# Output tail on the scalar engine: per-half waiting on the expert-row gathers, and a tidier semaphore list

A Trainium2 kernel in raw Bass, reviewed for correctness before it was run.

## The reference

~~~python
import numpy as np
import jax
import jax.numpy as jnp
def _softmax(x, axis=-1):
    return jax.nn.softmax(x, axis=axis)
def _gelu(x):
    return jax.nn.gelu(x, approximate=True)
def _silu(x):
    return jax.nn.silu(x)
def _sigmoid(x):
    return jax.nn.sigmoid(x)
def _layernorm(x, axis=-1, eps=1e-05):
    m = jnp.mean(x, axis=axis, keepdims=True)
    v = jnp.var(x, axis=axis, keepdims=True)
    return (x - m) / jnp.sqrt(v + eps)
def _scatter_add(tgt, idx, src, axis=0):
    return tgt.at[idx].add(src)
def _segment_sum(src, seg, n):
    return jax.ops.segment_sum(src, seg, n)
kernel_name = 'mk_recurrent_d1_jaxref_r8_1c6bea'
def setup_inputs(seed: int=0):
    np.random.seed(seed)
    _w = jnp.asarray
    def _L0_attn_setup():
        import jax, jax.numpy as jnp
        import numpy as np
        B, S, D = (2, 256, 256)
        H = 16
        HD = D // H
        key = jax.random.key(seed)
        k1, k2, k3, k4, k5 = jax.random.split(key, 5)
        x = jax.random.normal(k1, (B, S, D), dtype=jnp.bfloat16)
        W_qkv = (jax.random.normal(k2, (D, 3 * D), dtype=jnp.float32) * (1.0 / np.sqrt(D))).astype(jnp.bfloat16)
        b_qkv = (jax.random.normal(k3, (3 * D,), dtype=jnp.float32) * 0.02).astype(jnp.bfloat16)
        W_out = (jax.random.normal(k4, (D, D), dtype=jnp.float32) * (1.0 / np.sqrt(D))).astype(jnp.bfloat16)
        b_out = (jax.random.normal(k5, (D,), dtype=jnp.float32) * 0.02).astype(jnp.bfloat16)
        return {'x': x, 'W_qkv': W_qkv, 'b_qkv': b_qkv, 'W_out': W_out, 'b_out': b_out}
    _L0_attn_in = _L0_attn_setup()
    def _L0_ffn_setup():
        import jax, jax.numpy as jnp
        import numpy as np
        HIDDEN = 256
        NUM_EXPERTS = 32
        TOP_K = 4
        MOE_INTER = 96
        GROUP = 2
        NUM_CHUNK = NUM_EXPERTS // GROUP
        CHUNK_INTER = 128
        SMALL_SCALE = 0.05
        def _routing(x2d, gate_w):
            logits = x2d @ gate_w.T
            rw = jax.nn.softmax(logits.astype(jnp.float32), axis=-1)
            scores = jax.nn.sigmoid(logits.astype(jnp.float32))
            _, sel = jax.lax.top_k(scores, TOP_K)
            w = jnp.take_along_axis(rw, sel, axis=-1)
            w = w / w.sum(axis=-1, keepdims=True)
            return (w.astype(x2d.dtype), sel)
        def _moe(x2d, Wg, Wu, Wd, cw):
            g = jnp.einsum('th,ehi->eti', x2d, Wg)
            u = jnp.einsum('th,ehi->eti', x2d, Wu)
            a = jax.nn.silu(g) * u * cw.T[:, :, None]
            return jnp.einsum('eti,eih->th', a, Wd)
        key = jax.random.key(seed)
        ks = jax.random.split(key, 8)
        s = 0.02
        B, S = (2, 256)
        return {'hidden_states': jax.random.normal(ks[0], (B, S, HIDDEN), jnp.float32), 'gate_w': jax.random.normal(ks[1], (NUM_EXPERTS, HIDDEN), jnp.float32) * s, 'Wg': jax.random.normal(ks[2], (NUM_EXPERTS, HIDDEN, MOE_INTER), jnp.float32) * s, 'Wu': jax.random.normal(ks[3], (NUM_EXPERTS, HIDDEN, MOE_INTER), jnp.float32) * s, 'Wd': jax.random.normal(ks[4], (NUM_EXPERTS, MOE_INTER, HIDDEN), jnp.float32) * s, 'cWg': jax.random.normal(ks[5], (NUM_CHUNK, HIDDEN, CHUNK_INTER), jnp.float32) * s, 'cWu': jax.random.normal(ks[6], (NUM_CHUNK, HIDDEN, CHUNK_INTER), jnp.float32) * s, 'cWd': jax.random.normal(ks[7], (NUM_CHUNK, CHUNK_INTER, HIDDEN), jnp.float32) * s}
    _L0_ffn_in = _L0_ffn_setup()
    _d = {'L0_attn_x': _L0_attn_in['x'], 'L0_attn_W_qkv': _L0_attn_in['W_qkv'], 'L0_attn_b_qkv': _L0_attn_in['b_qkv'], 'L0_attn_W_out': _L0_attn_in['W_out'], 'L0_attn_b_out': _L0_attn_in['b_out'], 'L0_ffn_gate_w': _L0_ffn_in['gate_w'], 'L0_ffn_Wg': _L0_ffn_in['Wg'], 'L0_ffn_Wu': _L0_ffn_in['Wu'], 'L0_ffn_Wd': _L0_ffn_in['Wd'], 'L0_ffn_cWg': _L0_ffn_in['cWg'], 'L0_ffn_cWu': _L0_ffn_in['cWu'], 'L0_ffn_cWd': _L0_ffn_in['cWd']}
    _x0 = _d['L0_attn_x']
    _d['L0_attn_x'] = jax.random.normal(jax.random.fold_in(jax.random.key(seed), 1), (2, 2048, 256), dtype=_x0.dtype)
    del _x0
    return _d
def reference(L0_attn_x, L0_attn_W_qkv, L0_attn_b_qkv, L0_attn_W_out, L0_attn_b_out, L0_ffn_gate_w, L0_ffn_Wg, L0_ffn_Wu, L0_ffn_Wd, L0_ffn_cWg, L0_ffn_cWu, L0_ffn_cWd):
    def _L0_attn_ref(x, W_qkv, b_qkv, W_out, b_out):
        import jax, jax.numpy as jnp
        import numpy as np
        B, S, D = (2, 256, 256)
        H = 16
        HD = D // H
        n_batch, n_tokens, _ = x.shape
        qkv = x @ W_qkv + b_qkv
        q, k, v = jnp.split(qkv, 3, axis=-1)
        q_h = q.reshape(n_batch, n_tokens, H, HD).transpose(0, 2, 1, 3)
        k_h = k.reshape(n_batch, n_tokens, H, HD).transpose(0, 2, 1, 3)
        v_h = v.reshape(n_batch, n_tokens, H, HD).transpose(0, 2, 1, 3)
        scale = jnp.asarray(np.sqrt(HD), dtype=x.dtype)
        coef = jnp.einsum('bhqd,bhkd->bhqk', q_h, k_h) / scale
        causal = jnp.tril(jnp.ones((n_tokens, n_tokens), dtype=bool))
        coef = jnp.where(causal[None, None], coef, jnp.asarray(-jnp.inf, dtype=coef.dtype))
        attn = jax.nn.softmax(coef, axis=-1)
        att_h = jnp.einsum('bhqk,bhkd->bhqd', attn, v_h)
        att = att_h.transpose(0, 2, 1, 3).reshape(n_batch, n_tokens, D)
        return att @ W_out + b_out
    def _L0_ffn_ref(hidden_states, gate_w, Wg, Wu, Wd, cWg, cWu, cWd):
        import jax, jax.numpy as jnp
        import numpy as np
        HIDDEN = 256
        NUM_EXPERTS = 32
        TOP_K = 4
        MOE_INTER = 96
        GROUP = 2
        NUM_CHUNK = NUM_EXPERTS // GROUP
        CHUNK_INTER = 128
        SMALL_SCALE = 0.05
        def _routing(x2d, gate_w):
            logits = x2d @ gate_w.T
            rw = jax.nn.softmax(logits.astype(jnp.float32), axis=-1)
            scores = jax.nn.sigmoid(logits.astype(jnp.float32))
            _, sel = jax.lax.top_k(scores, TOP_K)
            w = jnp.take_along_axis(rw, sel, axis=-1)
            w = w / w.sum(axis=-1, keepdims=True)
            return (w.astype(x2d.dtype), sel)
        def _moe(x2d, Wg, Wu, Wd, cw):
            g = jnp.einsum('th,ehi->eti', x2d, Wg)
            u = jnp.einsum('th,ehi->eti', x2d, Wu)
            a = jax.nn.silu(g) * u * cw.T[:, :, None]
            return jnp.einsum('eti,eih->th', a, Wd)
        B, S, H = hidden_states.shape
        T = B * S
        x = hidden_states.reshape(T, H)
        w, sel = _routing(x, gate_w)
        rows = jnp.arange(T)[:, None]
        cw_large = jnp.zeros((T, NUM_EXPERTS), x.dtype).at[rows, sel].add(w)
        cw_small = jnp.zeros((T, NUM_CHUNK), x.dtype).at[rows, sel // GROUP].add(w)
        large = _moe(x, Wg, Wu, Wd, cw_large)
        small = _moe(x, cWg, cWu, cWd, cw_small)
        return (large + SMALL_SCALE * small).reshape(B, S, H)
    x = L0_attn_x
    xn = _layernorm(x, axis=-1)
    s = _L0_attn_ref(xn, L0_attn_W_qkv, L0_attn_b_qkv, L0_attn_W_out, L0_attn_b_out)
    g = _silu(_L0_ffn_ref(xn, L0_ffn_gate_w, L0_ffn_Wg, L0_ffn_Wu, L0_ffn_Wd, L0_ffn_cWg, L0_ffn_cWu, L0_ffn_cWd))
    x = x + s * g
    return x
_drawn_inputs = setup_inputs
def setup_inputs(seed=0):
    import zlib
    import numpy as np
    out = dict(_drawn_inputs(seed))
    spreads = {}
    factors = {'L0_attn_W_qkv': 8.0,
     'L0_attn_b_qkv': 8.0,
     'L0_attn_W_out': 8.0,
     'L0_attn_b_out': 182.469,
     'L0_ffn_gate_w': 8.0,
     'L0_ffn_Wg': 8.0,
     'L0_ffn_Wu': 8.0,
     'L0_ffn_Wd': 8.0,
     'L0_ffn_cWg': 8.0,
     'L0_ffn_cWu': 8.0,
     'L0_ffn_cWd': 8.0}
    for name, (base, spread) in spreads.items():
        noise = np.random.default_rng([zlib.crc32(name.encode()), seed]).standard_normal(out[name].shape)
        drawn = base * np.exp(spread * noise) if base else spread * noise
        out[name] = jnp.asarray(drawn.astype(out[name].dtype))
    for name, factor in factors.items():
        out[name] = (out[name] * factor).astype(out[name].dtype)
    return out
~~~

## The kernel before

This version passed the check below.

Parts that the change does not touch are left out, as marked.

~~~python
import concourse.bass as bass
from concourse import mybir
from contextlib import ExitStack
def gated_attention_moe_kernel(
    nc: bass.Bass,
    x: bass.AP,
    w_qkv: bass.AP,
    bias_qk: bass.AP,
    bias_v: bass.AP,
    w_out: bass.AP,
    bias_out: bass.AP,
    gate_wt: bass.AP,
    wg: bass.AP,
    wu: bass.AP,
    wd: bass.AP,
    cwg: bass.AP,
    cwu: bass.AP,
    cwd: bass.AP,
    out: bass.AP,
):
    fp32 = mybir.dt.float32
    bf16 = mybir.dt.bfloat16
    u32 = mybir.dt.uint32
    i32 = mybir.dt.int32
    ALU = mybir.AluOpType
    ACT = mybir.ActivationFunctionType
    AX = mybir.AxisListType
    ds = bass.ds
    P = 128
    TOK, D = x.shape
    NT = TOK // P
    B = 2
    NQ = NT // B
    S = TOK // B
    H, HD = 16, 16
    HG = P // HD
    NG = H // HG
    E, _, IL = wg.shape
    C, _, IS = cwg.shape
    PER_CHUNK = E // C
    K = 4
    KC = D // P
    IT = IL + IS
    SMALL = 0.05
    EPS_BF16 = 1.00135803e-05
    TILES = TOK * K // P + E
    ROWS = (TILES + 2) * P
    PAY = D + 4
    NEG = -1.0e30
    CK = 1024
    V1 = HD + 1
    PAIRS = B * H // 2
    ALONE, STARTS, FULL, ENDS = range(4)
    EDGES = 10, 10
    with_tile = [[], list(range(NQ - EDGES[0], NQ)), [p for p in range(NQ) if p not in (NQ // 2 - 1, NQ - 1)],
                 list(range(EDGES[1]))]
    FULLS = (TILES - sum(EDGES)) // len(with_tile[FULL])
    BEFORE = (PAIRS - FULLS - 2) // 2
# ... lines 59 to 68 left out
    ORDER = list(range(1, NQ, 2)) + list(range(NQ - 2, -1, -2))
    UNITS = [(hh, i) for hh in range(2) for i in ORDER]
    NU = len(UNITS)
    OG = NQ // 2
# ... lines 73 to 78 left out
    CPS = first_chunk[-1]
# ... lines 80 to 85 left out
    sorted_rows = nc.dram_tensor("sorted_rows", [ROWS, PAY], bf16, kind="Internal").ap()
    expert_rows = nc.dram_tensor("expert_rows", [TILES * P, D], fp32, kind="Internal").ap()
    qk_dram = nc.dram_tensor("qk_dram", [B * NG, P, 2 * S], bf16, kind="Internal").ap()
    att_dram = nc.dram_tensor("att_dram", [PAIRS, P, NQ * 2 * HD], bf16, kind="Internal").ap()
    ctx = ExitStack()
    with ctx:
        def sb(name, shape, dt):
            return ctx.enter_context(nc.sbuf_tensor(name, shape, dt))
        def pb(name, shape, dt):
            return ctx.enter_context(nc.psum_tensor(name, shape, dt))
        def sem(name):
            return ctx.enter_context(nc.semaphore(name))
# ... lines 98 to 113 left out
        EE = NT * E
# ... lines 115 to 117 left out
        LATE = -(-o_x // D)
# ... lines 119 to 141 left out
        slot_f = routed(K, NT).rearrange("p (k t) -> p k t", k=K)
        y_flat = down[:, 0:NT * D]
        y_all = y_flat.rearrange("p (t d) -> p t d", t=NT)
        att_all = down[:, NT * D:NT * D + PAIRS * NQ * HD].bitcast(bf16).rearrange("p (m n) -> p m n", m=PAIRS)
        assert NT * D + PAIRS * NQ * HD <= (E + C) * D
        att_flat = work[:, 0:NT * D]
        att_rows = att_flat.rearrange("p (t d) -> p t d", t=NT)
        y_tanh = [work[:, NT * D + n * 4 * D:NT * D + (n + 1) * 4 * D].bitcast(fp32) for n in range(2)]
        o_last = NT * D + 8 * D
        att_t, s_round, s_biased = [[work[:, o_last + (2 * n + i) * 2 * D:o_last + (2 * n + i + 1) * 2 * D]
                                     for i in range(2)] for n in range(3)]
        assert o_last + 12 * D <= 9 * S
# ... lines 154 to 176 left out
        exp_first = sb("exp_first", [P, 1], bf16)
        std_b = sb("std_b", [P, NT], bf16)
        inv_std = sb("inv_std", [P, NT], fp32)
        row_max = sb("row_max", [P, NT], fp32)
        idx_f = sb("idx_f", [P, K, NT], fp32)
        chunk_f = sb("chunk_f", [P, K, NT], fp32)
        prob = sb("prob", [P, K, NT], fp32)
        prob_sum = sb("prob_sum", [P, NT], fp32)
        pair_b = sb("pair_b", [P, K, NT], bf16)
        pair_w = sb("pair_w", [P, K, NT], fp32)
        both_w = sb("both_w", [P, K, NT], fp32)
        both_b = sb("both_b", [P, K, NT], bf16)
        same = sb("same", [P, NT], fp32)
        tmp_s = sb("tmp_s", [P, NT], fp32)
        cnt_i = sb("cnt_i", [P, E], i32)
        cum = [sb(f"cum{n}", [P, E], fp32) for n in range(2)]
        tiles_of = sb("tiles_of", [P, E], fp32)
        first_row = sb("first_row", [P, E], fp32)
        owner_cmp = sb("owner_cmp", [P, 2, E], fp32)
        owner_f = sb("owner_f", [P, 2], fp32)
        owner_i = sb("owner_i", [P, 2], i32)
        owner_row = sb("owner_row", [1, 2 * P], i32)
        slot = sb("slot", [P, K, NT], u32)
        slot_now = sb("slot_now", [P, NT], u32)
        rows_in = sb("rows_in", [P, 2, PAY], bf16)
        rows_t = sb("rows_t", [P, KC, P], fp32)
        tanh_g = sb("tanh_g", [P, IT], fp32)
        silu_g = sb("silu_g", [P, IT], fp32)
        hidden = sb("hidden", [P, 2, P], fp32)
        hidden_t = sb("hidden_t", [P, 2, P], fp32)
        rows_out = sb("rows_out", [P, 2, D], fp32)
        top = sb("top", [P, 4, 2], bf16)
        inv_sum = sb("inv_sum", [P, 2, OG], fp32)
        att_sb = sb("att_sb", [P, NQ // 2, 2, 2, HD], bf16)
        ps_s = [pb(f"ps_s{n}", [P, CK], fp32) for n in range(2)]
        ps_t = [pb(f"ps_t{n}", [P, CK], bf16) for n in range(2)]
        ps_o = pb("ps_o", [P, 512], fp32)
        ps_f = pb("ps_f", [P, 512], fp32)
        ps_h = ps_o[:, 2 * P:4 * P]
        assert OG * V1 <= 2 * P
        ps_ft = ps_f[:, 0:P].bitcast(bf16)
        proj_bank = [ps_o, ps_f]
        x_loaded, consts_loaded = [sem(f"x_loaded{n}") for n in range(4)], sem("consts_loaded")
        up_loaded, down_loaded = sem("up_loaded"), sem("down_loaded")
        zero_filled, consts_made = sem("zero_filled"), sem("consts_made")
        dve_step, act_step, pool_step = sem("dve_step"), sem("act_step"), sem("pool_step")
        pool_mark, sp_mark, dve_mark, act_mark = sem("pool_mark"), sem("sp_mark"), sem("dve_mark"), sem("act_mark")
        var_ready, std_ready, xn_ready = sem("var_ready"), sem("std_ready"), sem("xn_ready")
        exp_ready, xt_copied_dve = sem("exp_ready"), sem("xt_copied_dve")
        centred, inv_std_ready, xn_ready_act = sem("centred"), sem("inv_std_ready"), sem("xn_ready_act")
        split_ready, xt_turned, xt_copied = sem("split_ready"), sem("xt_turned"), sem("xt_copied")
        logits_done, exp_neg_done = sem("logits_done"), sem("exp_neg_done")
        logits_shifted, exp_done = sem("logits_shifted"), sem("exp_done")
        chosen_ready, ranks_done = sem("chosen_ready"), sem("ranks_done")
        slots_ready, owners_ready, owners_loaded = sem("slots_ready"), sem("owners_ready"), sem("owners_loaded")
        scattered, router_over = [sem("scattered0"), sem("scattered1")], sem("router_over")
        proj_done, proj_read = sem("proj_done"), sem("proj_read")
        v_rounded, v_biased = sem("v_rounded"), sem("v_biased")
        qk_staged, qk_stored = sem("qk_staged"), [sem("qk_stored0"), sem("qk_stored1")]
        head_loaded = [sem("head_loaded0"), sem("head_loaded1")]
        top_found = sem("top_found")
        scores_done, scores_copied, rounded, max_taken = (
            sem("scores_done"), sem("scores_copied"), sem("rounded"), sem("max_taken"))
        turned, exps_done, pv_done = sem("turned"), sem("exps_done"), sem("pv_done")
        o_read, inv_done, att_stored = sem("o_read"), sem("inv_done"), sem("att_stored")
        rows_loaded = [sem(f"rows_loaded{n}") for n in range(2)]
        rows_stored = [sem(f"rows_stored{n}") for n in range(2)]
        rows_turned, rows_copied, up_done, tanh_done = sem("rows_turned"), sem("rows_copied"), sem("up_done"), sem("tanh_done")
        silu_done, hidden_done = sem("silu_done"), sem("hidden_done")
        hidden_turned, hidden_copied, down_done, rows_copied_out = (
            sem("hidden_turned"), sem("hidden_copied"), sem("down_done"), sem("rows_copied_out"))
        att_sorted = sem("att_sorted")
        att_loaded, over = [sem("att_loaded0"), sem("att_loaded1")], sem("over")
        gathered = [sem("gathered0"), sem("gathered1")]
        x_reloaded, out_stored = sem("x_reloaded"), sem("out_stored")
        att_turned, att_copied, s_projected, s_rounded = sem("att_turned"), sem("att_copied"), sem("s_projected"), sem("s_rounded")
        s_biased_done, y_tanh_done, y_silu_done = sem("s_biased_done"), sem("y_tanh_done"), sem("y_silu_done")
        gated_done, res_done = sem("gated_done"), sem("res_done")
        block = ctx.enter_context(nc.Block())
        XG = 4
        NH = NT // 2
        ACT_TILES = [t for t in range(NT) if t % 4 == 3]
        DVE_COPIES = (5, 7)
        CONSTS = 6
        TG = CK // P
        NX = NT * KC // TG
        QB = 512
        NP_V = NT // 2
        RANKS_AT = 4
        MADE = 15
        @block.sync
        def _(sp):
# ... lines 269 to 284 left out
            EARLY_UPS = 2
            def load_up(kc, half):
                for dst, pair, n in ((up_large, (wg, wu), E), (up_small, (cwg, cwu), C)):
                    sp.dma_start(dst[:, kc, :].rearrange("p (e h i) -> p e h i", e=n, h=2)[:, :, half, :],
                                 pair[half][:, kc * P:(kc + 1) * P, :].rearrange("e p i -> p e i"))\
                      .then_inc(up_loaded, 16)
            for n in range(EARLY_UPS):
# ... lines 292 to 299 left out
            def load_head(it, hh):
                for rows, at_ in ((q_head, 0), (k_head, S)):
                    sp.dma_start(rows[hh][0:HD, :],
                                 heads[ds(it * 2 + hh, 1), :, at_:at_ + S].rearrange("a p n -> (a p) n"))\
                      .then_inc(head_loaded[hh], 16)
            def next_head(it, hh):
                sp.wait_ge(scores_done, count(it, CPS, first_chunk[NQ * (hh + 1)]))
                load_head(it + 1, hh)
            def store_outputs(it):
                sp.wait_ge(o_read, count(it, 4, 4))
                sp.dma_start(att_dram[ds(it, 1), :, :].rearrange("a p n -> (a p) n"),
                             att_sb[:, :, :, :, :].rearrange("p a b c d -> p (a b c d)")).then_inc(att_stored, 16)
            sp.sem_inc(att_stored, 16)
            for hh in range(2):
                load_head(0, hh)
# ... lines 315 to 326 left out
            for seg in SEGMENTS:
# ... lines 328 to 330 left out
                if kind == STARTS:
                    sp.wait_ge(router_over, 1)
                    for par in range(2):
                        sp.sem_inc(rows_stored[par], 16)
                        sp.dma_start(rows_in[:, par, :], sorted_rows[par * P:(par + 1) * P, :])\
                          .then_inc(rows_loaded[par], 16)
                    sp.dma_start(down_large[0:IL, 0:LATE * D].rearrange("p (e d) -> p e d", e=LATE),
                                 wd[0:LATE, :, :].rearrange("e i d -> i e d")).then_inc(down_loaded, 16)
                with sp.Fori(max(first, 1), end) as it:
                    second_half = [p for p in with_tile[kind] if p >= NQ // 2]
                    for p in with_tile[kind]:
# ... lines 342 to 344 left out
                        sp.wait_ge(hidden_done, t * 2 + 2)
                        sp.dma_start(rows_in[:, ring, :], sorted_rows[ds((t + 2) * P, P), :])\
                          .then_inc(rows_loaded[ring], 16)
                        sp.wait_ge(rows_copied_out, t + 1)
                        sp.dma_start(expert_rows[ds(t * P, P), :], rows_out[:, ring, :])\
                          .then_inc(rows_stored[ring], 16)
                    if kind == ENDS:
                        for par in range(2):
                            sp.wait_ge(rows_loaded[par], 16 * (TILES // 2 + 1))
                            sp.wait_ge(rows_stored[par], 16 * (TILES // 2 + 1))
                        sp.sem_inc(over, 1)
                    if not second_half:
                        next_head(it, 0)
                    next_head(it, 1)
                    store_outputs(it)
            half = PAIRS // B
            def load_outputs(b):
                sp.dma_start(att_all[:, b * half:(b + 1) * half, :],
                             att_dram[b * half:(b + 1) * half, :, :].rearrange("m p n -> p m n"))\
                  .then_inc(att_loaded[b], 16)
            sp.wait_ge(att_stored, 16 * (SEGMENTS[-1][1] + 1))
            load_outputs(0)
            with sp.Fori(SEGMENTS[-1][1], PAIRS - 1) as it:
                for hh in range(2):
                    next_head(it, hh)
                store_outputs(it)
            sp.sem_inc(head_loaded[0], 32)
            store_outputs(PAIRS - 1)
            sp.wait_ge(att_stored, 16 * (PAIRS + 1))
            load_outputs(1)
            sp.wait_ge(pv_done, NU * PAIRS + NU)
            for n in range(XG):
                t = NT // XG
                sp.dma_start(x_again[:, n * t * D:(n + 1) * t * D].rearrange("p (t d) -> p t d", t=t),
                             x[n * t * P:(n + 1) * t * P, :].rearrange("(t p) d -> p t d", p=P)).then_inc(x_reloaded, 16)
            with sp.Fori(0, NT // 2) as m:
                sp.wait_ge(res_done, m + 1)
                sp.sem_inc(sp_mark, 1)
                sp.dma_start(out[ds(m * 2 * P, 2 * P), :].rearrange("(t p) d -> p t d", p=P),
                             y_flat[:, ds(m * 2 * D, 2 * D)].rearrange("p (t d) -> p t d", t=2)).then_inc(out_stored, 16)
            sp.wait_ge(out_stored, 16 * (NT // 2))
        @block.gpsimd
        def _(pool):
# ... lines 388 to 418 left out
            def scatter(k):
                for half in range(2):
                    mine = slice(half * NH, (half + 1) * NH)
                    if not isinstance(k, int):
                        pool.wait_ge(scattered[half], k * (16 * NH))
                        pool.sem_inc(pool_mark, 1)
                    pool.tensor_copy(slot_now[:, mine], slot[:, ds(k, 1), mine].rearrange("p a t -> p (a t)"))\
                        .then_inc(pool_step, 1)
                    pool.tensor_copy(pay_f[:, mine, D // 2:D // 2 + 2],
                                     pay_w[:, ds(k, 1), mine, :].rearrange("p a t w -> p (a t) w")).then_inc(pool_step, 1)
                    pool.wait_ge(pool_step, k * 4 + (half + 1) * 2)
                    pool.sem_inc(pool_mark, 1)
                    for t in range(NT)[mine]:
                        pool.indirect_dma_start(sorted_rows, bass.IndirectOffsetOnAxis(ap=slot_now[:, t:t + 1], axis=0),
                                                pay[:, t, :], None).then_inc(scattered[half], 16)
            scatter(0)
            with pool.Fori(1, K) as k:
                scatter(k)
            for half in range(2):
                pool.wait_ge(scattered[half], K * 16 * NH)
            pool.sem_inc(router_over, 1)
            pool.wait_ge(over, 1)
            for t in range(NT):
                pool.indirect_dma_start(y_all[:, t, :], None, expert_rows,
                                        bass.IndirectOffsetOnAxis(ap=slot[:, 0, t:t + 1], axis=0))\
                    .then_inc(gathered[t // NH], 16)
            with pool.Fori(1, K) as k:
                for half in range(2):
                    mine = slice(half * NH, (half + 1) * NH)
                    pool.wait_ge(gathered[half], k * (16 * NH))
                    pool.sem_inc(pool_mark, 1)
                    pool.tensor_copy(slot_now[:, mine], slot[:, ds(k, 1), mine].rearrange("p a t -> p (a t)"))\
                        .then_inc(pool_step, 1)
                    pool.wait_ge(pool_step, k * 2 + (4 * K - 1 + half))
                    pool.sem_inc(pool_mark, 1)
                    for t in range(NT)[mine]:
                        pool.indirect_dma_start(y_all[:, t, :], None, expert_rows,
                                                bass.IndirectOffsetOnAxis(ap=slot_now[:, t:t + 1], axis=0),
                                                compute_op=ALU.add).then_inc(gathered[half], 16)
            pool.wait_ge(x_reloaded, 16 * XG)
            with pool.Fori(0, NT // 2) as m:
                pool.wait_ge(gated_done, m + 3)
                pool.sem_inc(pool_mark, 1)
                y = y_flat[:, ds(m * 2 * D, 2 * D)]
                pool.tensor_tensor(y, y, x_again[:, ds(m * 2 * D, 2 * D)], ALU.add).then_inc(res_done, 1)
        @block.scalar
        def _(act):
# ... lines 466 to 472 left out
            for n, t in enumerate(ACT_TILES):
                act.wait_ge(centred, n + 1)
                act.activation(pay[:, t, 0:D], x_sb[:, t, :], ACT.Identity, scale=inv_std[:, t:t + 1])\
                   .then_inc(xn_ready_act, 1)
            for n in range(NX):
# ... lines 478 to 480 left out
                act.activation(xnt[:, :, n * 4 * P:(n + 1) * 4 * P],
                               ps_t[n % 2][:, :].rearrange("p (c t) -> p c t", c=KC), ACT.Copy).then_inc(xt_copied, 1)
            act.wait_ge(logits_done, 1)
            act.activation(r_a, ps_s[0][:, :].rearrange("p (t e) -> p t e", t=NT), ACT.Exp, scale=-1.0)\
               .then_inc(exp_neg_done, 1)
            act.wait_ge(logits_shifted, 1)
            act.activation(r_b, r_b, ACT.Exp).then_inc(exp_done, 1)
            for n in range(NP_V):
                act.wait_ge(proj_done, n + 1)
                if n >= 2:
                    act.wait_ge(v_biased, 2 * (n - 1))
                act.activation(v_round[n % 2], proj_bank[n % 2][:, :], ACT.Copy).then_inc(v_rounded, 1)
            act.wait_ge(split_ready, 1)
            for n in range(B * NG * 2):
                if n >= 2:
                    act.wait_ge(qk_stored[n % 2], 16 * (n // 2))
                for c in range(S // QB):
                    m = NP_V + n * (S // QB) + c
                    act.wait_ge(proj_done, m + 1)
                    act.activation(stage[n % 2][:, c * QB:(c + 1) * QB], proj_bank[m % 2][:, :], ACT.Copy)\
                       .then_inc(proj_read, 1)
                act.wait_ge(proj_read, (n + 1) * (S // QB))
                g, w = (n // 2) % NG, n % 2
                act.activation(stage[n % 2], stage[n % 2], ACT.Identity,
                               bias=bqk_f[:, 2 * g + w:2 * g + w + 1]).then_inc(qk_staged, 1)
            act.sem_inc(exps_done, CPS)
            def turned_out(t):
                act.wait_ge(hidden_turned, t + 1)
                act.activation(hidden_t[:, :, :], ps_h.rearrange("p (c t) -> p c t", c=2), ACT.Copy)\
                   .then_inc(hidden_copied, 1)
                tokens_out(t + 1)
            def tokens_out(t):
                act.wait_ge(rows_turned, t + 1)
                act.activation(rows_t[:, :, :], ps_ft.rearrange("p (c t) -> p c t", c=KC), ACT.Copy)\
                   .then_inc(rows_copied, 1)
            def tanh_of_gate(t):
                act.wait_ge(up_done, t + 1)
                act.activation(tanh_g[:, :], ps_f[:, 0:IT], ACT.Tanh, scale=0.5).then_inc(tanh_done, 1)
            def result_out(t, ring, stores):
                act.wait_ge(down_done, t + 1)
                act.wait_ge(rows_stored[ring], stores * 16)
                act.activation(rows_out[:, ring, :], ps_h, ACT.Copy).then_inc(rows_copied_out, 1)
            def copy_scores(it, u):
                for n, (a, w) in enumerate(chunks(UNITS[u][1])):
                    c = first_chunk[u] + n
                    if by_act[c]:
                        act.wait_ge(scores_done, count(it, CPS, c + 1))
                        act.activation(score[u % 3][:, a:a + w], ps_s[c % 2][:, 0:w], ACT.Copy)\
                           .then_inc(scores_copied, 1)
            def attention_step(it, seg):
                kind = seg[0]
                for u, (hh, i) in enumerate(UNITS):
                    act.wait_ge(pv_done, count(it, NU, u - 1))
                    for n, (a, w) in enumerate(chunks(i)):
                        c = first_chunk[u] + n
                        act.wait_ge(turned, count(it, CPS, c + 1))
                        act.activation(probs_t[u % 2][:, a:a + w], ps_t[c % 2][:, 0:w], ACT.Exp, scale=HD ** -0.5)\
                           .then_inc(exps_done, 1)
                    if u + 2 < NU:
                        copy_scores(it, u + 2)
                    if kind == STARTS and u < 2 * with_tile[kind][0]:
                        if u == 2 * with_tile[kind][0] - 4:
                            tokens_out(0)
                        elif u == 2 * with_tile[kind][0] - 2:
                            tanh_of_gate(0)
                        elif u == 2 * with_tile[kind][0] - 1:
                            turned_out(0)
                    if u // 2 in with_tile[kind]:
                        t, ring, pair = row_tile(seg, it, u // 2)
                        if u % 2 == 0:
                            tanh_of_gate(t + 1)
                            result_out(t, ring, pair(0) + 1)
                        else:
                            turned_out(t + 1)
            for seg in SEGMENTS:
                with act.Fori(seg[1], seg[2]) as it:
                    attention_step(it, seg)
            act.wait_ge(pv_done, NU * PAIRS + NU)
            for half in range(2):
                act.wait_ge(gathered[half], 16 * NH * K)
            act.sem_inc(s_rounded, 2)
            with act.Fori(0, NT // 4) as w:
                for par in range(2):
                    act.wait_ge(y_silu_done, w * 2 + par + 1)
                    act.activation(y_tanh[par], y_flat[:, ds((w * 2 + par) * 2 * D, 2 * D)], ACT.Tanh, scale=0.5)\
                       .then_inc(y_tanh_done, 1)
                for par in range(2):
                    act.wait_ge(att_turned, w * 2 + par + 1)
                    act.activation(att_t[par], ps_t[par][:, 0:2 * D], ACT.Copy).then_inc(att_copied, 1)
                for par in range(2):
                    act.wait_ge(s_projected, w * 2 + par + 1)
                    act.wait_ge(s_biased_done, w * 2 + par + 1)
                    act.activation(s_round[par], proj_bank[par][:, :], ACT.Copy).then_inc(s_rounded, 1)
        @block.vector
        def _(dve):
            steps = [0]
            def step(ins):
                steps[0] += 1
                ins.then_inc(dve_step, 1)
                dve.wait_ge(dve_step, steps[0])
            def group(*ins):
                for i in ins:
                    steps[0] += 1
                    i.then_inc(dve_step, 1)
                dve.wait_ge(dve_step, steps[0])
            for t in range(NT):
                if t % (NT // XG) == 0:
                    dve.wait_ge(x_loaded[t // (NT // XG)], 16)
                steps[0] += 1
                dve.bn_stats(stats[:, t, :], x_sb[:, t, :]).then_inc(dve_step, 1)
            dve.wait_ge(dve_step, steps[0])
            for t in range(NT):
                steps[0] += 1
                dve.bn_aggr(moments[:, t, :], stats[:, t, :]).then_inc(dve_step, 1)
            dve.wait_ge(dve_step, steps[0])
            group(dve.tensor_copy(mean_b[:, :], moments[:, :, 0]), dve.tensor_copy(var_b[:, :], moments[:, :, 1]))
            step(dve.tensor_copy(mean_f[:, :], mean_b[:, :]))
            step(dve.tensor_scalar(neg_mean[:, :], mean_f[:, :], -1.0, None, ALU.mult))
            dve.tensor_scalar(var_b[:, :], var_b[:, :], EPS_BF16, None, ALU.add).then_inc(var_ready, 1)
            dve.wait_ge(consts_loaded, 16 * CONSTS)
            for n in range(3):
                step(dve.tensor_copy(gate_split[:, n, :], gate_sb[:, :]))
                if n < 2:
                    step(dve.tensor_tensor(gate_sb[:, :], gate_sb[:, :], gate_split[:, n, :], ALU.subtract))
            dve.tensor_copy(bqk_f[:, :], bqk_sb[:, :]).then_inc(split_ready, 1)
            dve.wait_ge(std_ready, 1)
            step(dve.reciprocal(inv_std[:, :], std_b[:, :]))
            dve.tensor_copy(tmp_s[:, 0:1], inv_std[:, 0:1]).then_inc(inv_std_ready, 1)
            mine = [t for t in range(NT) if t not in ACT_TILES]
            for t in mine:
                steps[0] += 1
                dve.tensor_scalar(x_sb[:, t, :], x_sb[:, t, :], mean_f[:, t:t + 1], None, ALU.subtract)\
                   .then_inc(dve_step, 1)
            for n, t in enumerate(mine):
                dve.wait_ge(dve_step, steps[0] - len(mine) + n + 1)
                dve.tensor_scalar(pay[:, t, 0:D], x_sb[:, t, :], inv_std[:, t:t + 1], None, ALU.mult)\
                   .then_inc(xn_ready, 1)
            for n in DVE_COPIES:
                dve.wait_ge(xt_turned, n + 1)
                dve.tensor_copy(xnt[:, :, n * 4 * P:(n + 1) * 4 * P],
                                ps_t[n % 2][:, :].rearrange("p (c t) -> p c t", c=KC)).then_inc(xt_copied_dve, 1)
            dve.wait_ge(consts_made, MADE)
            step(dve.tensor_copy(iota_f[:, :], iota_i[:, :]))
# ... lines 624 to 631 left out
            for t in range(NT):
                steps[0] += 1
                dve.max(top_val[:, t, :], r_a[:, t, :]).then_inc(dve_step, 1)
            for t in range(NT):
                dve.wait_ge(dve_step, steps[0] - NT + t + 1)
                dve.max_index(top_idx[:, t, :], top_val[:, t, :], r_a[:, t, :]).then_inc(top_found, 1)
            dve.wait_ge(top_found, NT)
# ... lines 639 to 707 left out
            dve.tensor_scalar(owner_i[:, :], owner_f[:, :], float(E - 1), None, ALU.min).then_inc(owners_ready, 1)
            dve.sem_inc(rounded, CPS)
            dve.sem_inc(max_taken, NU)
            dve.sem_inc(o_read, 4)
            dve.wait_ge(proj_done, NP_V + B * NG * 2 * (S // QB))
            dve.wait_ge(v_biased, 2 * NP_V)
# ... lines 714 to 775 left out
            for seg in SEGMENTS:
                with dve.Fori(seg[1], seg[2]) as it:
                    attention_step(it, seg)
            dve.sem_inc(s_biased_done, 2)
            dve.sem_inc(gated_done, 2)
            dve.sem_inc(y_silu_done, 2)
            dve.wait_ge(pv_done, NU * PAIRS + NU)
            for b in range(B):
                dve.wait_ge(att_loaded[b], 16)
                dve.tensor_copy(att_rows[:, b * NQ:(b + 1) * NQ, :].rearrange("p i (m c) -> p m i c", m=PAIRS // B),
                                att_all[:, b * PAIRS // B:(b + 1) * PAIRS // B, :].rearrange("p m (i c) -> p m i c", i=NQ))\
                   .then_inc(att_sorted, 1)
                with dve.Fori(b * NQ // 4, (b + 1) * NQ // 4) as w:
                    for par in range(2):
                        y = y_flat[:, ds((w * 2 + par) * 2 * D, 2 * D)]
                        dve.wait_ge(y_tanh_done, w * 2 + par + 1)
                        dve.sem_inc(dve_mark, 1)
                        dve.scalar_tensor_tensor(y, y_tanh[par], 1.0, y, ALU.add, ALU.mult).then_inc(y_silu_done, 1)
                    for par in range(2):
                        dve.wait_ge(s_rounded, w * 2 + par + 3)
                        dve.wait_ge(gated_done, w * 2 + par + 1)
                        dve.tensor_tensor(s_biased[par].rearrange("p (t d) -> p t d", t=2),
                                          s_round[par].rearrange("p (t d) -> p t d", t=2),
                                          bo_sb[:, :].unsqueeze(1).to_broadcast([P, 2, D]), ALU.add)\
                           .then_inc(s_biased_done, 1)
                    for par in range(2):
                        dve.wait_ge(y_silu_done, w * 2 + par + 3)
                        dve.wait_ge(s_biased_done, w * 2 + par + 3)
                        dve.sem_inc(dve_mark, 1)
                        y = y_flat[:, ds((w * 2 + par) * 2 * D, 2 * D)]
                        dve.scalar_tensor_tensor(y, y, 0.5, s_biased[par], ALU.mult, ALU.mult).then_inc(gated_done, 1)
        @block.tensor
        def _(pe):
# ... lines 809 to 825 left out
            for n in range(NX):
# ... lines 827 to 831 left out
                for kc in range(KC):
                    for i in range(4):
                        mm = pe.transpose(ps_t[n % 2][:, (kc * 4 + i) * P:(kc * 4 + i + 1) * P],
                                          pay[:, 4 * n + i, kc * P:(kc + 1) * P], ident[:, :])
                mm.then_inc(xt_turned, 1)
# ... lines 837 to 840 left out
            for n in range(NP_V):
                if n >= 2:
                    pe.wait_ge(v_rounded, n - 1)
                for i in range(2):
                    t = 2 * n + i
                    for kc in range(KC):
                        mm = pe.matmul(proj_bank[n % 2][:, i * D:(i + 1) * D], xnt[:, kc, t * P:(t + 1) * P],
                                       wqkv_sb[:, kc, 2 * D:3 * D], start=(kc == 0), stop=(kc == KC - 1))
                mm.then_inc(proj_done, 1)
            for n in range(B * NG * 2):
                if n == RANKS_AT:
                    pe.wait_ge(chosen_ready, 1)
                    pe.wait_ge(logits_shifted, 1)
                    for dst, left in ((ps_s[0], later), (ps_s[1], ones)):
                        for half in range(2):
                            mm = pe.matmul(dst[:, half * 512:(half + 1) * 512], left[:, :], chosen[:, half * 512:(half + 1) * 512],
                                           start=True, stop=True)
                    mm.then_inc(ranks_done, 1)
                b, g, w = n // (2 * NG), (n // 2) % NG, n % 2
                for c in range(S // QB):
# ... lines 861 to 865 left out
                    for kc in range(KC):
                        mm = pe.matmul(proj_bank[(NP_V + m) % 2][:, :],
                                       wqkv_sb[:, kc, w * D + g * P:w * D + (g + 1) * P],
                                       xnt[:, kc, b * S + c * QB:b * S + (c + 1) * QB],
                                       start=(kc == 0), stop=(kc == KC - 1))
                    mm.then_inc(proj_done, 1)
            pe.sem_inc(scores_done, CPS)
            pe.sem_inc(turned, CPS)
            pe.sem_inc(pv_done, NU)
            pe.wait_ge(proj_read, B * NG * 2 * (S // QB))
            pe.wait_ge(slots_ready, 1)
# ... lines 877 to 896 left out
            def turn(it, u):
                for n, (a, w) in enumerate(chunks(UNITS[u][1])):
# ... lines 899 to 902 left out
                    for s in range(0, w, P):
                        mm = pe.transpose(ps_t[c % 2][:, s:s + P], score[u % 3][:, a + s:a + s + P], ident[:, :])
                    mm.then_inc(turned, 1)
            def outputs(it, u):
# ... lines 907 to 911 left out
                for k in range(i + 1):
                    mm = pe.matmul(ps_o[:, o:o + V1], probs_t[u % 2][:, k * P:(k + 1) * P],
                                   values[:, ds(it * (NQ * 2 * V1) + (k * 2 + hh) * V1, V1)],
                                   start=(k == 0), stop=(k == i))
                mm.then_inc(pv_done, 1)
# ... lines 917 to 1004 left out
            for b in range(B):
                pe.wait_ge(att_sorted, b + 1)
                with pe.Fori(b * NQ // 4, (b + 1) * NQ // 4) as w:
                    for par in range(2):
                        for i in range(2 * KC):
                            mm = pe.transpose(ps_t[par][:, i * P:(i + 1) * P],
                                              att_flat[:, ds((w * 2 + par) * 2 * D + i * P, P)], ident[:, :])
                        mm.then_inc(att_turned, 1)
                    for par in range(2):
                        pe.wait_ge(att_copied, w * 2 + par + 1)
                        pe.wait_ge(s_rounded, w * 2 + par + 1)
                        for i in range(2):
                            for kc in range(KC):
                                mm = pe.matmul(proj_bank[par][:, i * D:(i + 1) * D],
                                               att_t[par][:, (i * KC + kc) * P:(i * KC + kc + 1) * P],
                                               wout_sb[:, kc, :], start=(kc == 0), stop=(kc == KC - 1))
                        mm.then_inc(s_projected, 1)
def kernel(L0_attn_x, L0_attn_W_qkv, L0_attn_b_qkv, L0_attn_W_out, L0_attn_b_out, L0_ffn_gate_w,
           L0_ffn_Wg, L0_ffn_Wu, L0_ffn_Wd, L0_ffn_cWg, L0_ffn_cWu, L0_ffn_cWd):
# ... lines 1024 to 1043 left out
    for name, a in ins.items():
        a = np.ascontiguousarray(a)
        arrays[f"in_{name}"] = a
        args[name] = nc.dram_tensor(f"in_{name}", a.shape, mb.dt.from_np(a.dtype), kind="ExternalInput").ap()
    out = nc.dram_tensor("out_rows", (x.shape[0] * x.shape[1], d), mb.dt.float32, kind="ExternalOutput").ap()
# ... lines 1049 to 1052 left out
~~~

## The change

The scalar engine's tail applies tanh to the gathered expert sums, evacuates the transposed attention rows and rounds the output projection. It used to wait for the gathers of both token halves before its first trip. The change splits its loop in two: tiles 0–15 start once `gathered[0]` is complete, so half of the tail overlaps the remaining gathers of the second half. The two free credits on `s_rounded` move ahead of the gather waits, and two semaphores the scalar engine does not need are dropped.

~~~diff
--- before.py
+++ after.py
@@ -218,10 +218,10 @@
         proj_bank = [ps_o, ps_f]
         x_loaded, consts_loaded = [sem(f"x_loaded{n}") for n in range(4)], sem("consts_loaded")
         up_loaded, down_loaded = sem("up_loaded"), sem("down_loaded")
         zero_filled, consts_made = sem("zero_filled"), sem("consts_made")
-        dve_step, act_step, pool_step = sem("dve_step"), sem("act_step"), sem("pool_step")
-        pool_mark, sp_mark, dve_mark, act_mark = sem("pool_mark"), sem("sp_mark"), sem("dve_mark"), sem("act_mark")
+        dve_step, pool_step = sem("dve_step"), sem("pool_step")
+        pool_mark, sp_mark, dve_mark = sem("pool_mark"), sem("sp_mark"), sem("dve_mark")
         var_ready, std_ready, xn_ready = sem("var_ready"), sem("std_ready"), sem("xn_ready")
         exp_ready, xt_copied_dve = sem("exp_ready"), sem("xt_copied_dve")
         centred, inv_std_ready, xn_ready_act = sem("centred"), sem("inv_std_ready"), sem("xn_ready_act")
         split_ready, xt_turned, xt_copied = sem("split_ready"), sem("xt_turned"), sem("xt_copied")
@@ -555,23 +555,23 @@
             for seg in SEGMENTS:
                 with act.Fori(seg[1], seg[2]) as it:
                     attention_step(it, seg)
             act.wait_ge(pv_done, NU * PAIRS + NU)
+            act.sem_inc(s_rounded, 2)
             for half in range(2):
                 act.wait_ge(gathered[half], 16 * NH * K)
-            act.sem_inc(s_rounded, 2)
-            with act.Fori(0, NT // 4) as w:
-                for par in range(2):
-                    act.wait_ge(y_silu_done, w * 2 + par + 1)
-                    act.activation(y_tanh[par], y_flat[:, ds((w * 2 + par) * 2 * D, 2 * D)], ACT.Tanh, scale=0.5)\
-                       .then_inc(y_tanh_done, 1)
-                for par in range(2):
-                    act.wait_ge(att_turned, w * 2 + par + 1)
-                    act.activation(att_t[par], ps_t[par][:, 0:2 * D], ACT.Copy).then_inc(att_copied, 1)
-                for par in range(2):
-                    act.wait_ge(s_projected, w * 2 + par + 1)
-                    act.wait_ge(s_biased_done, w * 2 + par + 1)
-                    act.activation(s_round[par], proj_bank[par][:, :], ACT.Copy).then_inc(s_rounded, 1)
+                with act.Fori(half * NH // 4, (half + 1) * NH // 4) as w:
+                    for par in range(2):
+                        act.wait_ge(y_silu_done, w * 2 + par + 1)
+                        act.activation(y_tanh[par], y_flat[:, ds((w * 2 + par) * 2 * D, 2 * D)], ACT.Tanh, scale=0.5)\
+                           .then_inc(y_tanh_done, 1)
+                    for par in range(2):
+                        act.wait_ge(att_turned, w * 2 + par + 1)
+                        act.activation(att_t[par], ps_t[par][:, 0:2 * D], ACT.Copy).then_inc(att_copied, 1)
+                    for par in range(2):
+                        act.wait_ge(s_projected, w * 2 + par + 1)
+                        act.wait_ge(s_biased_done, w * 2 + par + 1)
+                        act.activation(s_round[par], proj_bank[par][:, :], ACT.Copy).then_inc(s_rounded, 1)
         @block.vector
         def _(dve):
             steps = [0]
             def step(ins):
~~~

## The check

The check is the build for the chip, then a run in the instruction-level simulator with its race detector on. The run must end, and the outputs must be finite and agree with the reference within bounds. The ways it can end:

A. it passes
B. a data race: two accesses to the same memory (SBUF, PSUM or DRAM) that nothing orders, a PSUM bank conflict among them
C. a semaphore race: a wait that different increments can meet, or an increment or clear that is not ordered with a wait and can change what the wait sees
D. deadlock or hang: instructions wait on each other for ever, whether the build finds the cycle, the simulator stops, or the run times out
E. NaN or inf turns up in an output or on the way
F. wrong values: finite, but they differ from the reference by more than the check allows
G. a read of memory that was never written or still holds another tile's data, or an access out of bounds
H. the build refuses the kernel: no space, an operand or instruction that the hardware rules do not allow, or a check of the builder such as low-precision accumulation
I. the chip stops the program with an error

## The review, before the run

Sizes: TOK = 4096, so NT = 32, NQ = NH = 16, K = 4, D = 256.

**Gathered rows (`y_flat`), the main risk.** The gathers write `y_all[:, t, :]` and increment `gathered[t // NH]`. Each half receives 16 DMAs × 16 × 4 passes = 1024, which is exactly `16 * NH * K`, so the wait can only be met by every DMA of that half. The new loops are `Fori(0, 4)` and `Fori(4, 8)`. Trip w touches tiles 4w to 4w+3, so the first loop covers tiles 0–15 and the second 16–31. That matches `t // NH`. Half-1 gathers still in flight write only tiles 16–31 while the first loop reads tiles 0–15.

**Other users of `y_flat`.** None of them waits on `gathered`, so each must inherit the order.
- Vector waits `y_tanh_done, w * 2 + par + 1`, which follows the scalar read of the same pair.
- Pool waits `gated_done, m + 3`, with 2 credits given beforehand.
- SP waits `res_done, m + 1`.

For m ≥ 8 the chain leads back to the scalar engine's wait on `gathered[1]`. For m < 8, Pool and SP touch only half 0. Pool has issued every gather before it enters this loop.

**Would the race check see `ds(...)` as the whole tensor?** The earlier version already had scalar reading one pair while vector wrote another through `ds`, unordered, and it passed. Real addresses must be what is compared.

**Moved `act.sem_inc(s_rounded, 2)`.** It lets the tensor engine's `s_rounded >= 1` and `>= 2` pass earlier. The projection into `proj_bank` also waits `att_copied, w * 2 + par + 1`. That comes from a scalar activation after the `gathered[0]` wait and after all earlier scalar reads of `ps_o` and `ps_f`. Vector's last reads of `ps_o` precede `att_sorted`, which the tensor engine also waits for. Vector needs `w * 2 + par + 3`, so the credits alone never release it.

**`work` buffers.** `y_tanh`, `att_t` and `s_round` reuse attention space. The scalar engine still waits `pv_done, NU * PAIRS + NU` first, after the last tensor-engine use. `y_tanh` reuse is held by `y_silu_done`, `att_t` reuse by `s_projected` of the previous trip, and `s_round` reuse by `s_biased_done`. All these counts run on w, which continues at 4 in the second loop.

**PSUM.** `ps_t[par]` is rewritten only after the tensor engine has waited `att_copied` for the previous trip. If it runs ahead into trip 4 while scalar waits on `gathered[1]`, the data just sits there.

**Deadlock.** Vector and tensor already split at `b * NQ // 4`, the same boundary at 4. `gathered[1]` depends only on Pool, whose gather loop waits on `over`, its own steps and `gathered`, never on the tail. `x_again` comes after all gathers are issued and needs only `pv_done`. `att_loaded[1]` needs stored outputs, not the scalar tail. No cycle.

**A wait right before a loop.** `gathered[half]` is now followed directly by `act.Fori`, where a `sem_inc` used to follow it. The tensor engine does the same with `att_sorted`, then a loop with a dynamic `att_flat` read, and that passed.

**`x_again`.** Its placement is in omitted lines. Its load was never ordered with the gathers and still follows `pv_done`, so no overlap with the gathers is added.

**Removed semaphores.** No visible line uses `act_step` or `act_mark`. A use in an omitted line of the scalar block would stop the build.

**Numerics.** The same instructions run on the same operands; nothing new is read uninitialised.

Least trust: the early half-0 tail beside half-1 gathers, closed by the tile arithmetic; then the unseen lines for the removed names.

A 91%, B 3%, C 2%, D 1%, E 0.3%, F 0.7%, G 0.5%, H 1%, I 0.5%.

Forecast: A.

## The result

The version passed the check.

## Which parts matter

Each of these was run through the same check:

- the change without its part at lines 222 to 223 (from `dve_step, act_step, pool_step = sem("dve_step"), sem("act_step"), sem(`) of the kernel before: passed the check
- the change without its part at lines 559 to 573 (from `for half in range(2):`) of the kernel before: passed the check

## Why

The change splits one loop of eight trips into `Fori(half * NH // 4, (half + 1) * NH // 4)`, with the wait on `gathered[half]` in front of each part. With NH = 16 the parts are trips 0–3 and 4–7. The safety question is whether the first part can touch bytes that half-1 gathers still write.

**Tile boundary.** Trip w reads `y_flat[:, ds((w * 2 + par) * 2 * D, 2 * D)]` for par 0 and 1, which is tiles 4w to 4w+3. Trips 0–3 cover tiles 0–15, and trips 4–7 cover 16–31. The gathers signal `gathered[t // NH]`, so the semaphore halves are the same tiles.

When `gathered[0]` is full, half-1 DMAs may still be adding, but only into tiles 16–31. A bound counted in pairs, `half * NH // 2`, would have run trips 4–7 on tiles 16–31 after only `gathered[0]` (not run).

**Full count.** Half 0 receives 16 DMAs of 16 increments in each of 4 passes. That is 1024, equal to `16 * NH * K`. The Trainium skill's DMA page says an intermediate value does not tell which bytes have landed. Here the wait asks for every increment the half ever gets, so it is met only by complete data. A smaller multiple could have let the tail read partial sums (not run).

**Engines that do not wait for the full gather count.** Vector writes a pair only after `dve.wait_ge(y_tanh_done, w * 2 + par + 1)`, which comes from the scalar read. Pool waits `gated_done, m + 3`. At m = 8 that is 11: two credits and nine increments, so pair 8 is done, the first pair of trip 4. The scalar engine issues that pair's tanh after the wait on `gathered[1]`. SP follows Pool through `res_done`. For m < 8 Pool and SP touch only tiles 0–15.

**The credits on `s_rounded`.** `act.sem_inc(s_rounded, 2)` sits above `for half in range(2):`, so it runs once. The tensor engine's first two waits, 1 and 2, pass on the credits. It also waits `att_copied, w * 2 + par + 1`, which comes from a scalar instruction after the gather wait.

Inside the half loop the credits would have reached four. Vector's wait for `w * 2 + par + 3` could then have passed before the scalar engine wrote that trip's `s_round[par]` (not run).

**Continuing w.** The second loop starts at 4, so every count of the form `w * 2 + par + n` carries on. Two loops from 0 would have repeated tiles 0–15 on waits already met (not run).

**No cycle.** Pool's gather loop stands before its `x_reloaded` wait and its residual loop. It depends on `over`, its own steps and `gathered`, none of which needs the scalar tail.

**The dropped semaphores.** The build accepted the kernel without `act_step` and `act_mark`, so no line that was built needs them. Leaving out this part passed, and leaving out the loop split passed. Neither part relies on the other.

**Not settled.** No trace or timing is shown. From Pool's waits alone, when `gathered[0]` is full, passes 2 and 3 of half 1 are not yet shown complete. If the gathers finish before `pv_done` reaches its count, the split gains nothing. The runs do not show how much overlap happened.

## On a chip

The simulator pass does not show that the tail gets shorter on a chip; nothing shown measures that. The order on a chip rests on the DMA page of the Trainium skill, by which data has landed once the full completion count has arrived, and on the code waiting for all 1024 increments of each half.

## The review in hindsight

The forecast was right. The deciding step was "Trip w touches tiles 4w to 4w+3, so the first loop covers tiles 0–15 and the second 16–31. That matches `t // NH`." Together with the total of 1024 increments it closes the main risk.

The second useful step was asking what orders the engines that never wait for the full `gathered` count. The review followed vector, Pool and SP back to the scalar wait and placed the boundary at m = 8, which the counts confirm: two credits and nine increments.

The moved credits were checked against both readers of `s_rounded`, with `att_copied` found as the real gate on the projection.

The suspicion about a wait placed directly before `act.Fori` was closed by comparison with the tensor engine's `att_sorted` wait, and the pass agrees. The doubt about the removed names was left to the build, and the build accepted them. The result contradicts no step of the review, though its "None of them waits on `gathered`" passes over Pool's own waits between the gather passes, which never ask for the full count.

## What to carry to other kernels

When one wait for all data is split into a wait per part, check that the loop bounds, in the units of the loop index, cover exactly the tiles each semaphore counts. Check that each wait asks for the full total of its part, since a partial DMA count does not tell which bytes have landed. Then trace every other engine that uses the buffer without that wait back to it, at the first index of the second part. Keep one-time credits outside the new loop and let the index continue across the parts.
